# A change to a kernel

A Trainium2 kernel in raw Bass. Each change is traced through the code before it is run; then its result is given, and at the end why.

## The inputs

The reference program's inputs, by name, type and shape:

~~~text
L0_attn_x: float32 [2, 1024, 128]
L0_attn_miu_x: float32 [1, 1, 128]
L0_attn_lambda_: float32 [5, 1, 1, 128]
L0_attn_A_lora: float32 [128, 160]
L0_attn_B_lora: float32 [5, 32, 128]
L0_attn_td_miu: float32 [1, 1, 128]
L0_attn_td_A: float32 [128, 64]
L0_attn_td_B: float32 [64, 128]
L0_attn_u: float32 [2, 64]
L0_attn_Wr: float32 [128, 128]
L0_attn_Wk: float32 [128, 128]
L0_attn_Wv: float32 [128, 128]
L0_attn_Wg: float32 [128, 128]
L0_attn_Wo: float32 [128, 128]
L0_attn_gn_gamma: float32 [128]
L0_attn_gn_beta: float32 [128]
L0_ffn_router_w: float32 [128, 16]
L0_ffn_w1: float32 [16, 128, 256]
L0_ffn_b1: float32 [16, 256]
L0_ffn_w2: float32 [16, 256, 128]
L0_ffn_b2: float32 [16, 128]
L0_c: float32 [2, 128]
L0_wmod: float32 [128, 768]
L1_attn_Wq: float32 [128, 512]
L1_attn_Wk: float32 [128, 512]
L1_attn_Wv: float32 [128, 512]
L1_attn_Wo: float32 [512, 128]
L1_ffn_gate_w: float32 [8, 128]
L1_ffn_w1: float32 [8, 128, 704]
L1_ffn_w2: float32 [8, 704, 128]
L1_ffn_w3: float32 [8, 128, 704]
L1_c: float32 [2, 128]
L1_wmod: float32 [128, 768]
~~~

## The kernel

This version passes the check below. Parts that the changes do not touch are left out, as marked.

~~~python
from contextlib import ExitStack
import numpy as np
import concourse.bass as bass
from concourse import mybir
F32 = mybir.dt.float32
I32 = mybir.dt.int32
U32 = mybir.dt.uint32
ALU = mybir.AluOpType
ACT = mybir.ActivationFunctionType
AX = mybir.AxisListType
P = 128
BATCH, SEQ, C = 2, 1024, 128
CHUNKS = SEQ // P
TILES = BATCH * CHUNKS
LN_EPS = 1e-5
RW_HEADS, RW_DIM = 2, 64
LORA = 32
MIXES = 5
TD_RANK = 64
LEAF = 32
# ... lines 21 to 27 left out
BATCHES = ((0, 4), (4, 6), (6, 7), (7, 8))
W0 = 2 * F0 + 3
PAY0 = C
# ... lines 31 to 36 stand in the diff
TAIL1 = F1 - FULL1 * P
T1 = 256
ROUTED1 = CHUNKS - 1
# ... lines 40 to 51 left out
def shape_constants():
    i = np.arange(P)
    row, col = i[:, None], i[None, :]
    parts = {}
    parts["ident"] = (row == col)
# ... lines 57 to 66 stand in the diff
        leaf.append((s // (2 * m) == t // (2 * m)) & (s % (2 * m) < m) & (t % (2 * m) >= m))
    parts["leaf"] = np.concatenate(leaf, axis=1)
    parts["iota16"] = np.broadcast_to(np.arange(E0), (P, E0))
    parts["iota15"] = np.broadcast_to(np.arange(EXTRA0), (P, EXTRA0))
    parts["first16"] = np.broadcast_to(P * np.arange(E0), (P, E0))
    parts["full16"] = parts["first16"] + P
    parts["to_over16"] = OVER0 - parts["full16"]
    parts["iota_tile"] = np.broadcast_to(np.concatenate([np.arange(WIDE1), np.arange(NARROW1)]), (P, TABLE1))
    parts["pair"] = 2 * (row + SEQ * np.repeat(np.arange(BATCH), 2) - P) + np.tile(np.arange(2), BATCH)
    parts["base4"] = (row == 0) * CAP1 * np.arange(E1_LIVE)[None, :]
    parts["spare1"] = 2 * BATCH * SEQ + row + P * np.arange(2)[None, :]
    at, cols = {}, 0
    for name, a in parts.items():
        at[name] = (cols, cols + a.shape[1])
        cols += a.shape[1]
    return at, np.concatenate([np.asarray(a, np.float32) for a in parts.values()], axis=1)
CONST_AT, _ = shape_constants()
CONST_COLS = max(b for _, b in CONST_AT.values())
def bass_adaln_stack(nc, t, out):
    ctx = ExitStack()
    with ctx:
        def sb(name, shape, dt=F32):
            return ctx.enter_context(nc.sbuf_tensor(name, shape, dt))
        def sem(name):
            return ctx.enter_context(nc.semaphore(name))
        const = sb("const", [P, CONST_COLS])
        def cst(name):
            a, b = CONST_AT[name]
            return const[:, a:b]
# ... lines 96 to 101 left out
        quad = ctx.enter_context(nc.psum_tensor("quad", [P, 4, 512], F32))
        bank = [quad[:, i, :] for i in range(4)]
        bank.append(None)
        pair = ctx.enter_context(nc.psum_tensor("pair", [P, 1024], F32))
        bank[4] = ctx.enter_context(nc.psum_tensor("bank6", [P, 512], F32))
# ... lines 107 to 166 left out
def rwkv_phase(nc, t, const, x_sb, x_bc, eps_pow, mod_col, mod_row, bank, pair, cst, W0T, mv, rstd, W1, s_w1, s_w2,
               sbw_all, h_all, blank, s_fill, router, s_router, gate, s_gate1, wall, s_wall, mx, oh, idf, ends,
               slot, s_sent):
    with ExitStack() as ctx:
        def sb(name, shape, dt=F32):
            return ctx.enter_context(nc.sbuf_tensor(name, shape, dt))
        def sem(name):
            return nc.alloc_semaphore(name)
# ... lines 175 to 189 left out
        FIRST, NEXT, REST = (0, 1), (1, 4), (4, CHUNKS)
# ... lines 191 to 284 left out
        new = sb("r_new", [P, len(BATCHES), E0 + 1])
# ... lines 286 to 306 left out
        def _(sp):
# ... lines 308 to 338 left out
            sp.dma_start(staged[TAIL1:P, :, 2 * F1 + MAIN1:],
                         blank[TAIL1:P, 0:1, 0:C].to_broadcast([P - TAIL1, E1_LIVE, C])).then_inc(s_w2, 16)
            sp.dma_start(t["moe0_slots"][0:USED_ROWS, :].rearrange("(q p) n -> p q n", p=P),
                         blank[:, 0:1, 0:C].to_broadcast([P, USED_ROWS // P, C])).then_inc(s_slab, 16)
            sp.dma_start(wall[:, :, :], t["experts0"].rearrange("e p n -> p e n")).then_inc(s_wall, 16)
            slots = t["moe1_slots"].rearrange("(q k p) n -> k p q n", k=2, p=P)
            for k in range(2):
                sp.dma_start(slots[k], blank[:, k:k + 1, :].to_broadcast([P, SLOTS1 // T1, PAY])).then_inc(s_fill, 16)
# ... lines 347 to 360 left out
        def _(dve):
# ... lines 362 to 365 left out
            dve.memset(new[:, 0, 0:1], 0.0).then_inc(s_zero, 1)
# ... lines 367 to 381 left out
            def columns(layer):
                dve.wait_ge(s_cols, layer + 1)
                cols = bank[3][:, layer * 4:(layer + 1) * 4].rearrange("p (n b) -> p n b", n=2)
                for n in range(2):
                    dve.tensor_scalar(mod_col[:, layer, n, :], cols[:, n, :], float(n), None, ALU.add).then_inc(s_colv, 1)
# ... lines 387 to 400 left out
            def norm_rows_of(layer):
                dve.wait_ge(s_rows, 2 * layer + 2)
                srows = bank[4 + layer][:, :].rearrange("p (k b n) -> p k b n", k=2, b=BATCH)
                for k in range(2):
                    dve.tensor_scalar(sbw_all[:, layer, k], srows[:, k], float(k), None, ALU.add).then_inc(s_sbw, 1)
# ... lines 406 to 529 left out
                dve.tensor_tensor_scan(ends[:, k, :], cst("ones")[:, 0:E0 + 1], new[:, k, :], 0.0, ALU.mult,
                                       ALU.add).then_inc(s_place, 1)
# ... lines 532 to 635 left out
        def _(pool):
# ... lines 637 to 652 left out
            def shifts(c0, c1):
                done = 2 * ((FIRST, NEXT, REST).index((c0, c1)) - 1)
# ... lines 655 to 752 left out
        def _(act):
# ... lines 754 to 771 left out
            def norm(n):
                act.wait_ge(s_shift, 2 if n < NEXT[1] else 4)
                for b in range(BATCH):
                    c = n + b * CHUNKS
                    act.activation(xn[:, b, :], x_bc[:, b, n, :], ACT.Identity, bias=shift0[:, c:c + 1],
                                   scale=rstd[:, c:c + 1]).then_inc(s_xn, 1)
# ... lines 778 to 826 left out
            def step(i, q, prepare, tail):
# ... lines 828 to 852 left out
                if prepare:
                    act.wait_ge(s_ktT, i + 1)
                    act.activation(ktm[:, :, :], bank[4][:, 0:N].rearrange("p (b n) -> p b n", b=BATCH),
                                   ACT.Copy).then_inc(s_ktm, 1)
# ... lines 857 to 860 left out
                act.activation(att[0:64, :, 64:128], scores[0:64, :, 160:224], ACT.Copy).then_inc(s_off, 1)
                act.activation(att[0:32, :, 32:64], scores[0:32, :, 224:256], ACT.Copy).then_inc(s_off, 1)
                act.activation(att[64:96, :, 96:128], scores[64:96, :, 224:256], ACT.Copy).then_inc(s_off, 1)
# ... lines 864 to 873 left out
        def _(pe):
# ... lines 875 to 893 left out
            def lora(n):
                pe.wait_ge(s_xm, n + 1)
                pe.matmul(bank[1][:, 0:N], a_lora[:, 0:P], xm[:, :, :].rearrange(flat), start=True, stop=True)
                pe.matmul(bank[1][3 * LORA:4 * LORA, N:2 * N], a_lora[:, P:P + LORA], xm[:, :, :].rearrange(flat),
                          start=True, stop=True, tile_position=(0, 3 * LORA)).then_inc(s_lora, 1)
            def mix(n):
# ... lines 900 to 902 left out
                for f in range(4):
                    rows = slice(f * LORA, (f + 1) * LORA)
                    pe.matmul(mixed(f), b_pad[rows, f, :], lh[rows, :], start=True, stop=True,
                              tile_position=(f * LORA, 0))
                rows = slice(3 * LORA, 4 * LORA)
                pe.matmul(mixed(4), b_last[rows, :], lh4[rows, :], start=True, stop=True,
                          tile_position=(3 * LORA, 0)).then_inc(s_mix, 1)
# ... lines 910 to 947 left out
            def leaf_scores(slot, k_op, r_op):
                for u in range(4):
                    h, b = u // 2, u % 2
                    rows = slice(h * RW_DIM, (h + 1) * RW_DIM)
                    for k in range(4):
                        cols = slice(b * P + k * LEAF, b * P + (k + 1) * LEAF)
                        pe.matmul(pair[k * LEAF:(k + 1) * LEAF, u * 256 + slot * LEAF:u * 256 + (slot + 1) * LEAF],
                                  k_op[rows, cols], r_op[rows, cols], start=True, stop=True,
                                  tile_position=(h * RW_DIM, k * LEAF))
# ... lines 957 to 984 left out
            def first_rows(k):
                out, first, count, wide = blocks(k)
# ... lines 987 to 994 left out
            def ranks(k):
                out, first, count, wide = blocks(k)
# ... lines 997 to 1004 left out
            def step(i, q, prepare, tail):
# ... lines 1006 to 1055 left out
                for b in range(BATCH):
                    for h in range(RW_HEADS):
                        rows, at = slice(h * RW_DIM, (h + 1) * RW_DIM), (h * BATCH + b) * 256
                        last = pe.matmul(pair[0:64, at + 160:at + 224], kl[6][rows, b * P:b * P + 64],
                                         rl[6][rows, b * P + 64:b * P + 128], start=True, stop=True,
                                         tile_position=(h * RW_DIM, 0))
# ... lines 1062 to 1091 left out
                for b in range(BATCH):
                    for h in range(RW_HEADS):
                        cols = slice(h * RW_DIM, (h + 1) * RW_DIM)
                        last = pe.matmul(bank[5][cols, N + b * P + h * RW_DIM:N + b * P + (h + 1) * RW_DIM],
                                         ktm[:, b, cols], v_sb[:, b, cols], start=True, stop=True,
                                         tile_position=(0, h * RW_DIM), skip_group_check=True)
# ... lines 1098 to 1115 left out
def gather_results(pool, t, yt, slot, c, s_back):
    for b in range(BATCH):
        n = b * CHUNKS + c
        pool.indirect_dma_start(out=yt[:, n, :], out_offset=None, in_=t["moe0_slots"],
                                in_offset=bass.IndirectOffsetOnAxis(ap=slot[:, n:n + 1], axis=0)).then_inc(s_back[c], 16)
def expert_phase(nc, t, const, bank, cst, wall, s_wall, h_all, ends, s_sent, mx, gate,
                 gate_rows, s_gate, yt, weight, slot, s_back):
    with ExitStack() as ctx:
        def sb(name, shape, dt=F32):
            return ctx.enter_context(nc.sbuf_tensor(name, shape, dt))
        def sem(name):
            return nc.alloc_semaphore(name)
# ... lines 1128 to 1179 left out
        def _(act):
            act.wait_ge(s_grow, 1)
            act.activation(gate_rows[:, :, :], bank[6][:, 0:E1_LIVE * C].rearrange("p (e n) -> p e n", e=E1_LIVE),
                           ACT.Copy).then_inc(s_growc, 1)
            act.activation(weight[:, :], mx[:, :, 0], ACT.Exp, scale=-1.0).then_inc(s_exp, 1)
# ... lines 1185 to 1190 left out
        def _(dve):
            for k in range(len(BATCHES)):
                dve.tensor_tensor(le[:, :, k, :], ends[0:1, k, None, 1:].to_broadcast([1, EXTRA0, E0]),
                                  cst("iota15")[0:1, :, None].to_broadcast([1, EXTRA0, E0]), ALU.is_le).then_inc(s_step, 1)
# ... lines 1195 to 1262 left out
def layer1_phase(nc, t, const, x_sb, x_bc, eps_pow, sbw, mod_col, mod_row, quad, bank, pair, cst, hT_all, W, s_w1, s_w2,
                 s_fill, gate_rows, yt, weight, slot0, s_back, wall, h_all, out):
    with ExitStack() as ctx:
        def sb(name, shape, dt=F32):
            return ctx.enter_context(nc.sbuf_tensor(name, shape, dt))
        def sem(name):
            return nc.alloc_semaphore(name)
        PER = BATCH * GROUPS
        UNITS = CHUNKS * PER
        LAST = UNITS - PER
        D = HL_DIM
        H = range(HPG)
        J = range(GROUPS)
        qk = [sb(f"h_qk{k}", [P, 2, P]) for k in range(PER)]
# ... lines 1277 to 1287 stand in the diff
        s_zero, s_proj, s_qkv = sem("h_s_zero"), sem("h_s_proj"), sem("h_s_qkv")
        s_tok, s_kqt, s_ng, s_outc = sem("h_s_tok"), sem("h_s_kqt"), sem("h_s_ng"), sem("h_s_outc")
# ... lines 1290 to 1295 stand in the diff
        nmv = sb("g_mv", [P, BATCH, 2])
        nrstd = sb("g_rstd", [P, BATCH])
# ... lines 1298 to 1306 left out
        cum = sb("g_cum", [P, BATCH, E])
# ... lines 1308 to 1313 left out
        cnt_i = sb("g_cnt_i", [1, E], I32)
# ... lines 1315 to 1356 left out
        s_cnt, s_tab, s_table = sem("g_s_cnt"), sem("g_s_tab"), sem("g_s_table")
# ... lines 1358 to 1382 left out
        def unit(i, k, d):
            return i + (k + d) // PER, (k + d) % PER
        def live(i, k, d, last=UNITS):
            return not isinstance(i, int) or 0 <= i * PER + k + d < last
        def upto(n, most):
            return min(n, most) if isinstance(n, int) else n
        def filled(i, k):
            return upto(i * PER + k + 2, UNITS + 3)
        def steps(eng, step):
            step(0, -2)
            step(0, -1)
            for i in range(2):
                for k in range(PER):
                    step(i, k)
            for n in range(0, CHUNKS - 3):
                for k in range(PER):
                    step(n + 2, k)
            for k in range(PER + 3):
                step(CHUNKS - 1, k)
        USUAL = {"stats": 3, "normalise": 4, "logits": 5, "top2": 6, "rank": 7, "slots": PER}
        def routed(i, k, part):
            for m in (i - 2, i - 1, i):
                if 0 <= m < ROUTED1 and (i - 1 - m) * PER + k == USUAL[part]:
                    return m
# ... lines 1407 to 1412 stand in the diff
            return n * len(F) + f
        def halves(n):
# ... lines 1415 to 1422 left out
        def up_bank(n, f):
            return quad[:, block_of(n, f) % 4, :]
# ... lines 1425 to 1430 left out
        COUNT = (CHUNKS - 1, PER + 1)
        LATE = 3
        @block.tensor
        def _(pe):
# ... lines 1435 to 1442 left out
            pe.wait_ge(s_w1, 16 * 5)
            pe.sem_inc(s_qkv, 2)
# ... lines 1445 to 1453 stand in the diff
                b, j = q // GROUPS, q % GROUPS
                cols = slice(j * P, (j + 1) * P)
# ... lines 1456 to 1458 left out
                pe.wait_ge(s_qkv, (now + 3) * 2)
# ... lines 1460 to 1467 left out
            def token_major(i, k):
                now = i * PER + k
                pe.wait_ge(s_kqt, upto((now + 2) * 2, UNITS * 2 + 2))
                pe.wait_ge(s_ng, upto(now + 2, UNITS + 3))
                if k % GROUPS == 3 and live(i, k, -4):
                    pe.wait_ge(s_outc, i * BATCH + (k - 3) // GROUPS)
                last = None
                if live(i, k, 1):
                    q = unit(i, k, 1)[1]
                    pe.wait_ge(s_qkv, (now + 3) * 2)
                    pe.transpose(token[:, 0:P], qk[q][:, 1, :], cst("ident"))
# ... lines 1479 to 1489 stand in the diff
                if last is not None:
                    last.then_inc(s_tok, 1)
            def products(i, k):
                now = i * PER + k
                pe.wait_ge(s_mask, now + 2)
                last = None
# ... lines 1496 to 1536 stand in the diff
                pe.nop(nofuse=True)
# ... lines 1538 to 1574 stand in the diff
                if (i, k) == (CHUNKS - 1, PER + 1):
                    pe.wait_ge(s_mask, UNITS + 3)
                    up(0, 0)
                    up(0, 1)
                if (i, k) == (CHUNKS - 1, PER + 2):
                    up(0, 2)
                    up(0, 3)
                if live(i, k, 2):
                    project(i, k)
                if live(i, k, 1) or live(i, k, -1) or live(i, k, -3):
# ... lines 1585 to 1602 stand in the diff
                    pe.wait_ge(f_x[n % NB], n // NB * 16 + 16)
                else:
                    pe.wait_ge(r_h, CHUNKS * BATCH)
# ... lines 1606 to 1624 left out
            def down(n):
# ... lines 1626 to 1629 left out
                for k in range(halves(n)):
                    if n:
                        pe.wait_ge(f_y, before(n - 1) + min(k + 1, halves(n - 1)))
                    cols = slice(k * P, (k + 1) * P)
                    for f in range(FULL1):
                        pe.matmul(acc[k], hid[n % 2][:, f, cols], w[:, 2 * F1 + f * C:2 * F1 + (f + 1) * C],
                                  start=(f == 0), stop=False)
                    pe.matmul(acc[k], hid[n % 2][:, FULL1, cols], w[:, 2 * F1 + MAIN1:], start=False,
# ... lines 1638 to 1644 stand in the diff
                    up(n, 0)
                    up(n, 1)
                    down(n - 1)
# ... lines 1648 to 1655 left out
        def _(act):
            act.sem_inc(s_x, BATCH)
            def enter(c, b):
                act.wait_ge(p_turn, c * BATCH + b + 1)
                act.activation(hT_all[:, b * CHUNKS + c, :], entering(c, b), ACT.Identity, bias=mod_col[:, 1, 0, b:b + 1],
                               scale=mod_col[:, 1, 1, b:b + 1]).then_inc(p_hT, 1)
            for b in range(BATCH):
                enter(0, b)
            def step(i, k):
                now = i * PER + k
                if (i, k) == (CHUNKS - 1, PER):
                    turn(0)
                if (i, k) == (CHUNKS - 1, PER + 2):
                    act.activation(warm[:, :], cst("ones")[:, 0:1], ACT.Silu)
                    silu(0, 0)
                    silu(0, 1)
                if live(i, k, 2):
                    q = unit(i, k, 2)[1]
                    act.wait_ge(s_proj, now + 3)
                    act.activation(qk[q][:, :, :], proj[:, 0:2 * P].rearrange("p (k n) -> p k n", k=2),
                                   ACT.Copy).then_inc(s_qkv, 1)
                    act.activation(vt[q][:, :], proj[:, 2 * P:3 * P], ACT.Copy,
                                   scale=cst("decay_inv")[:, 0:1]).then_inc(s_qkv, 1)
                    if enters(i, k):
                        enter(*enters(i, k))
                if live(i, k, 1):
# ... lines 1682 to 1694 stand in the diff
                    act.wait_ge(s_tok, filled(i, k))
                    act.wait_ge(s_x, m * BATCH + (b + 1))
                    act.activation(added[b][:, :], token[:, 3 * P:4 * P], ACT.Copy,
                                   scale=cst("decay_out")[:, 0:1]).then_inc(s_outc, 1)
                if live(i, k, 0):
                    act.wait_ge(s_left, now + 1)
# ... lines 1701 to 1707 stand in the diff
                    weigh(m)
            def weigh(m):
                act.wait_ge(r_gap, m + 1)
                act.activation(eg[:, :], gap[:, :], ACT.Exp).then_inc(r_eg, 1)
            def turn(n):
                act.wait_ge(f_turn, n + 1)
                act.activation(x_of(n)[:, 0:halves(n) * P], turned[:, 0:halves(n) * P], ACT.Copy).then_inc(f_xT, 1)
# ... lines 1715 to 1733 left out
        def _(dve):
# ... lines 1735 to 1756 left out
            for k in range(PER):
                dve.memset(states[k][:, :], 0.0).then_inc(s_zero, 1)
            for q in range(2):
                dve.memset(hid[q][TAIL1:P, FULL1, :], 0.0).then_inc(f_blank, 1)
            dve.memset(lg[:, :, :], -3.0e38).then_inc(s_zero, 1)
# ... lines 1762 to 1768 stand in the diff
                for b in range(BATCH):
                    dve.bn_stats(nst[:, b, :], x_bc[:, b, bass.ds(m, 1), :]).then_inc(r_st, 1)
                dve.wait_ge(r_st, m * 4 + 2)
                dve.nop(nofuse=True)
# ... lines 1773 to 1791 left out
            def top2(m, count=True):
# ... lines 1793 to 1804 left out
                dve.tensor_tensor(oh[:, :, :, :],
                                  cst("iota16")[:, None, None, 0:E].to_broadcast([P, BATCH, 2, E]),
                                  idf[:, :, :, None].to_broadcast([P, BATCH, 2, E]), ALU.is_equal).then_inc(r_oh, 1)
# ... lines 1808 to 1812 left out
                dve.tensor_tensor(cum[:, 1, :], cum[:, 0, :], ohs[:, 0, :], ALU.add).then_inc(r_cum, 1)
            def ranked(m):
# ... lines 1815 to 1818 left out
                dve.tensor_tensor(place[:, :, :, :], oh[:, :, :, :],
                                  ranks.rearrange("p (b e) -> p b e", b=BATCH)[:, :, None, :]
                                  .to_broadcast([P, BATCH, 2, E]), ALU.mult).then_inc(r_place, 1)
            def slots(m):
# ... lines 1823 to 1825 left out
                dve.tensor_tensor(cum[:, 0, :], cum[:, 1, :], ohs[:, 1, :], ALU.add).then_inc(r_cum, 1)
# ... lines 1827 to 1830 left out
            def weights(m):
# ... lines 1832 to 1835 left out
                dve.reciprocal(pay[:, :, 0, C + 1], den[:, :]).then_inc(r_cw, 1)
                dve.wait_ge(r_cw, m * 3 + 2)
# ... lines 1838 to 1858 stand in the diff
                if m == EARLY_CHUNK:
                    early_table()
                for name, part in (("stats", stats), ("normalise", normalise), ("logits", logits), ("top2", top2)):
                    m = routed(i, k, name)
                    if m is not None:
                        part(m)
                a = 0 if live(i, k, 1) else 2
# ... lines 1866 to 1873 stand in the diff
                if 0 <= i < CHUNKS - 1 and k == 2:
# ... lines 1875 to 1881 stand in the diff
                dve.max(full_mx[:, :], full[:, :]).then_inc(s_full, 1)
                dve.wait_ge(s_full, 2)
# ... lines 1884 to 1887 left out
                dve.tensor_scalar(full_base[:, :], full_e[:, :], float(CAP1), None, ALU.mult).then_inc(s_full, 1)
                dve.tensor_tensor(full_oh[:, :], cst("iota16")[0:1, 0:E], full_e[:, 0:1].to_broadcast([1, E]),
# ... lines 1890 to 1892 left out
                dve.scalar_tensor_tensor(out=full_row[:, :], in0=cst("iota16")[0:1, 0:EARLY1], scalar=float(T1),
                                         in1=full_base[:, 0:1].to_broadcast([1, EARLY1]), op0=ALU.mult, op1=ALU.add)\
                    .then_inc(s_early, 1)
            def table():
# ... lines 1897 to 1901 left out
                dve.tensor_scalar(cnt_i[:, :], cnt_i[:, :], 7, None, ALU.logical_shift_right).then_inc(s_tab, 1)
                dve.wait_ge(s_tab, 4)
                dve.tensor_scalar(pairs_i[:, :], cnt_i[:, :], 1, None, ALU.logical_shift_right).then_inc(s_tab, 1)
                dve.tensor_copy(ends[:, :], cnt_i[:, :]).then_inc(s_tab, 1)
# ... lines 1906 to 1920 left out
                dve.tensor_tensor_scan(pair_ends[:, :], cst("ones")[0:1, 0:E], npair[:, :], 0.0, ALU.mult,
                                       ALU.add).then_inc(s_tab, 1)
                dve.wait_ge(s_tab, 10)
                dve.tensor_scalar(taken[:, 1:], pair_ends[:, :], float(WIDE1), None, ALU.min).then_inc(s_tab, 1)
# ... lines 1925 to 1932 left out
                dve.tensor_tensor_scan(ends[:, :], cst("ones")[0:1, 0:E], rest[:, :], 0.0, ALU.mult,
                                       ALU.add).then_inc(s_tab, 1)
# ... lines 1935 to 1947 left out
                dve.tensor_scalar(expert_of[:, :], te[:, :], float(E - 1), None, ALU.min).then_inc(s_tab, 1)
# ... lines 1949 to 1966 left out
                dve.tensor_scalar(row_of[:, wide], rt[:, wide], float(T1), None, ALU.mult).then_inc(s_tab, 1)
                dve.wait_ge(s_tab, 27)
                dve.tensor_scalar(row_of[:, narrow], rt[:, narrow], float(P), None, ALU.mult).then_inc(s_table, 1)
# ... lines 1970 to 2035 left out
        def _(pool):
# ... lines 2037 to 2055 left out
            def products(m):
                for b in range(BATCH):
                    pool.wait_ge(r_h, m * BATCH + (b + 1))
                    pool.tensor_tensor(gprod[:, b, :, :], gate_rows[:, :, :],
                                       pays[m % 2][:, b, 0:1, 0:C].to_broadcast([P, E, C]), ALU.mult).then_inc(r_gl, 1)
            def payload(m):
# ... lines 2062 to 2065 left out
                pool.tensor_scalar(pay[:, :, :, C], pay[:, :, :, C], float(4 * P), None, ALU.add).then_inc(r_pay, 1)
            def ready(m):
# ... lines 2068 to 2070 left out
                pool.nop(nofuse=True)
            def send(m, b, k):
                pay, slot = pays[m % 2], slots_of[m % 2]
                pool.indirect_dma_start(out=t["moe1_slots"], out_offset=bass.IndirectOffsetOnAxis(
                    ap=slot[:, b * 2 + k:b * 2 + k + 1], axis=0), in_=pay[:, b, k, :], in_offset=None)\
# ... lines 2076 to 2079 left out
            for q in range(2):
                pool.tensor_scalar(pays[q][:, :, :, C], cst("pair").rearrange("p (b k) -> p b k", b=BATCH),
                                   float(2 * P * (q - 1)), None, ALU.add).then_inc(s_gset, 1)
            pool.wait_ge(s_gset, 4)
            spread(0)
# ... lines 2085 to 2091 stand in the diff
                                        in_offset=bass.IndirectOffsetOnAxis(ap=slot0[:, n:n + 1], axis=0))\
                    .then_inc(s_back[c], 16)
            def chunk(i, first=2, last=False):
                if first >= 2:
# ... lines 2096 to 2100 left out
                if first >= 1:
# ... lines 2102 to 2155 left out
            for b in range(BATCH):
                part = slice(b * CHUNKS, b * CHUNKS + ROUTED1)
# ... lines 2158 to 2161 left out
                pool.tensor_tensor(back[b][:, :, 0, :], back[b][:, :, 0, :],
                                   mod_row[:, 1, 1, b:b + 1, :].to_broadcast([P, ROUTED1, C]), ALU.mult).then_inc(f_sum, 1)
                pool.wait_ge(f_sum, b * 3 + 2)
                pool.tensor_tensor(x_sb[:, part, :], x_sb[:, part, :], back[b][:, :, 0, :], ALU.add).then_inc(f_sum, 1)
        @block.sync
        def _(sp):
# ... lines 2168 to 2180 left out
            def load(n):
                s = halves(n)
                rows, at = (full_row, n) if n < EARLY1 else (row_of, entry(n))
                row = sp.value_load(rows[0:1, at:at + 1], min_val=0, max_val=SLOTS1 - s * P)
# ... lines 2185 to 2264 left out
~~~

## The check

Each version is built for the chip and then run in the instruction-level simulator with its race detector on. The run must end, and the outputs must be finite and agree with the reference within bounds. A version can fail by a data race, a semaphore race, a deadlock, NaN or inf, wrong values, a read of memory that it has not written, or a refusal by the build. The simulator fills memory that was never written with NaN and refuses most reads of bytes that still belong to an earlier tile.

## Change 1, to the kernel above

~~~diff
--- before.py
+++ after.py
@@ -31,6 +31,7 @@
 HL_HEADS, HL_DIM = 16, 32
 GROUPS = HL_HEADS * HL_DIM // P
 HPG = P // HL_DIM
+HL_SUB = 64
 GAMMA = 0.99
 E1, E1_LIVE, F1 = 8, 4, 704
 FULL1 = F1 // P
@@ -57,10 +58,12 @@
     parts["before"] = (row < col)
     parts["ones"] = np.ones((P, P))
     parts["head2"] = (row // RW_DIM == col // RW_DIM)
-    parts["causal"] = np.concatenate([row <= col, row < col, row <= col], axis=1)
+    early, late = row % HL_SUB, np.arange(HL_SUB)[None, :]
+    parts["causal"] = np.concatenate([early <= late, early < late, early <= late], axis=1)
     parts["decay_row"] = np.broadcast_to(GAMMA ** (col + 1.0), (P, P))
     parts["decay_out"] = GAMMA ** (row + 1.0)
     parts["decay_inv"] = GAMMA ** -(row + 1.0)
+    parts["decay_half"] = np.where(row < HL_SUB, 1.0, GAMMA ** P)
     s, t = row % LEAF, np.arange(LEAF)[None, :]
     leaf = [(s // 2 == t // 2) & (s <= t)]
     for m in (2, 4, 8, 16):
@@ -1277,11 +1280,13 @@
         vt = [sb(f"h_vt{k}", [P, P]) for k in range(PER)]
         kqt = [sb(f"h_kqt{k}", [P, 2, P]) for k in range(PER)]
         kg = [sb(f"h_kg{k}", [P, 2, P]) for k in range(PER)]
-        masked = [sb(f"h_masked{k}", [P, HPG, 3 * P]) for k in range(4)]
+        S = HL_SUB
+        masked = [sb(f"h_masked{k}", [P, HPG, 3 * S]) for k in range(4)]
         aT = [sb(f"h_aT{k}", [P, P]) for k in range(PER)]
         gT = [sb(f"h_gT{k}", [P, P]) for k in range(PER)]
         oT = [sb(f"h_oT{k}", [P, P]) for k in range(PER)]
         states = [sb(f"h_state{k}", [P, 3 * D]) for k in range(PER)]
+        mids = [sb(f"h_mid{k}", [P, 3 * D]) for k in range(4)]
         added = [sb(f"h_added{b}", [P, C]) for b in range(BATCH)]
         proj, token, left, right = pair[:, 0:512], pair[:, 512:1024], bank[4], bank[5]
         ranks = left[:, 3 * P + 8:3 * P + 8 + BATCH * E1_LIVE]
@@ -1290,6 +1295,7 @@
         s_row, s_mask, s_left, s_gc, s_oc = (sem("h_s_row"), sem("h_s_mask"), sem("h_s_left"), sem("h_s_gc"),
                                              sem("h_s_oc"))
         s_right, s_ac, s_st = sem("h_s_right"), sem("h_s_ac"), sem("h_s_st")
+        s_midkv, s_midg = sem("h_s_midkv"), sem("h_s_midg")
         s_gated, s_x = sem("h_s_gated"), sem("h_s_x")
         E = E1_LIVE
         nst = sb("g_st", [P, BATCH, 6])
@@ -1407,6 +1413,8 @@
             return None
         def head(h):
             return slice(h * D, (h + 1) * D)
+        def half(r):
+            return slice(r * S, (r + 1) * S)
         def beside(h):
             return (h + 1) % HPG
         def block_of(n, f):
@@ -1445,9 +1453,6 @@
             pe.sem_inc(s_kqt, 2)
             pe.sem_inc(s_ng, 3)
             pe.sem_inc(s_mask, 1)
-            pe.sem_inc(s_gc, 1)
-            pe.sem_inc(s_oc, 3)
-            pe.sem_inc(s_ac, 1)
             def project(i, k):
                 now = i * PER + k
                 m, q = unit(i, k, 2)
@@ -1479,11 +1484,13 @@
                     last = pe.transpose(token[:, P:2 * P], qk[q][:, 0, :], cst("ident"))
                 if live(i, k, -1):
                     q = unit(i, k, -1)[1]
-                    pe.wait_ge(s_gc, now + 1)
+                    pe.wait_ge(s_gc, now)
                     last = pe.transpose(token[:, 2 * P:3 * P], gT[q][:, :], cst("ident"))
                 if k % GROUPS == 2 and live(i, k, -3):
                     q = unit(i, k, -3)[1]
-                    pe.wait_ge(s_oc, now + 1)
+                    pe.wait_ge(s_oc, now - 2)
+                    if (i, k) == (CHUNKS - 1, PER + 2):
+                        pe.wait_ge(s_tab, 1)
                     for j in J:
                         last = pe.matmul(token[:, 3 * P:4 * P], oT[q - GROUPS + 1 + j][:, :], W["o"][:, j, :],
                                          start=(j == 0), stop=(j == GROUPS - 1))
@@ -1496,41 +1503,121 @@
                 if live(i, k, 1):
                     q = unit(i, k, 1)[1]
                     for a in range(2):
-                        for h in H:
-                            last = pe.matmul(quad[:, h, a * P:(a + 1) * P], qk[q][head(h), 1 - a, :],
-                                             qk[q][head(h), a, :], start=True, stop=True, tile_position=(h * D, 0))
+                        for r in range(2):
+                            for h in H:
+                                last = pe.matmul(quad[half(r), h, a * S:(a + 1) * S], qk[q][head(h), 1 - a, half(r)],
+                                                 qk[q][head(h), a, half(r)], start=True, stop=True,
+                                                 tile_position=(h * D, r * S))
                 if live(i, k, -1):
                     q = unit(i, k, -1)[1]
-                    pe.wait_ge(s_ac, now + 1)
-                    for h in H:
-                        last = pe.matmul(quad[:, h, 2 * P:3 * P], qk[q][head(h), 0, :], aT[q][head(h), :], start=True,
-                                         stop=True, tile_position=(h * D, 0))
+                    pe.wait_ge(s_ac, now)
+                    for r in range(2):
+                        for h in H:
+                            last = pe.matmul(quad[half(r), h, 2 * S:3 * S], qk[q][head(h), 0, half(r)],
+                                             aT[q][head(h), half(r)], start=True, stop=True,
+                                             tile_position=(h * D, r * S))
                 if last is not None:
                     last.then_inc(s_row, 1)
-            def from_states(i, k):
+            def banks_free(i, k):
                 now = i * PER + k
-                pe.wait_ge(s_gc, upto(now + 1, UNITS + 1))
-                pe.wait_ge(s_ac, upto(now + 1, UNITS + 1))
-                pe.wait_ge(s_oc, now + 1)
-                pe.wait_ge(s_st, upto(now + 6, UNITS))
+                if now >= 1:
+                    pe.wait_ge(s_gc, upto(now, UNITS))
+                    pe.wait_ge(s_ac, upto(now, UNITS))
+                if now >= 0:
+                    pe.wait_ge(s_midkv, upto(now + 1, UNITS))
+                if now >= 2:
+                    pe.wait_ge(s_midg, now - 1)
+                if now >= 3:
+                    pe.wait_ge(s_st, upto(now - 2, LAST))
+                    pe.wait_ge(s_oc, now - 2)
                 m = routed(i, k, "slots")
                 if m is not None:
                     pe.wait_ge(r_place, m * 2 + 1)
                 pe.nop(nofuse=True)
+            def chunk_left(i, k, r, part, first):
+                new = masked[(k - 1) % 4]
+                for h in H:
+                    k_op = kg[k][half(r), 1, head(h)] if part else vt[k][half(r), head(h)]
+                    last = pe.matmul(left[head(h), part * P + r * S:part * P + (r + 1) * S], k_op,
+                                     new[half(r), h, 0:S] if part else new[half(r), h, S:2 * S], start=first,
+                                     stop=True, tile_position=(r * S, h * D), skip_group_check=True)
+                return last
+            def chunk_right(i, k, r, part, first):
+                new, old = masked[(k - 1) % 4], masked[(k - 3) % 4]
+                q = unit(i, k, -2)[1]
+                for h in H:
+                    k_op = kg[q][half(r), 0, head(h)] if part else vt[q][half(r), head(h)]
+                    last = pe.matmul(right[head(beside(h)), half(r)], k_op,
+                                     old[half(r), h, 0:S] if part else new[half(r), h, 2 * S:3 * S], start=first,
+                                     stop=True, tile_position=(r * S, beside(h) * D), skip_group_check=True)
+                return last
+            def chunk_first(i, k):
+                for part in range(2):
+                    if live(i, k, 0):
+                        chunk_left(i, k, 0, part, part == 0)
+                    if live(i, k, -2):
+                        chunk_right(i, k, 1, part, part == 0)
+            def from_states(i, k):
+                now = i * PER + k
                 q = unit(i, k, -2)[1]
                 for part in range(2):
+                    for r in range(2):
+                        if live(i, k, 0):
+                            for h in H:
+                                of = mids[now % 4] if r else states[k]
+                                pe.matmul(left[head(h), part * P + r * S:part * P + (r + 1) * S],
+                                          of[head(h), D:2 * D] if part else of[head(h), 2 * D:3 * D],
+                                          qk[k][head(h), 1 - part, half(r)], start=False, stop=True,
+                                          tile_position=(h * D, h * D), skip_group_check=True)
+                        if live(i, k, -2):
+                            for h in H:
+                                of = mids[(now - 2) % 4] if r else states[q]
+                                pe.matmul(right[head(beside(h)), half(r)],
+                                          of[head(h), 0:D] if part else of[head(h), 2 * D:3 * D],
+                                          qk[q][head(h), 0, half(r)] if part else aT[q][head(h), half(r)],
+                                          start=False, stop=True, tile_position=(h * D, beside(h) * D),
+                                          skip_group_check=True)
+            def chunk_second(i, k):
+                now = i * PER + k
+                last_left, last_right = None, None
+                for part in range(2):
                     if live(i, k, 0):
-                        for h in H:
-                            pe.matmul(left[head(h), part * P:(part + 1) * P],
-                                      states[k][head(h), (0 if part else 2 * D):(D if part else 3 * D)],
-                                      qk[k][head(h), 1 - part, :], start=(part == 0), stop=False,
-                                      tile_position=(h * D, h * D), skip_group_check=True)
+                        last_left = chunk_left(i, k, 1, part, False)
                     if live(i, k, -2):
-                        for h in H:
-                            pe.matmul(right[head(beside(h)), 0:P],
-                                      states[q][head(h), (2 - part) * D:(3 - part) * D],
-                                      qk[q][head(h), 0, :] if part else aT[q][head(h), :], start=(part == 0),
-                                      stop=False, tile_position=(h * D, beside(h) * D), skip_group_check=True)
+                        last_right = chunk_right(i, k, 0, part, False)
+                near, far, done = live(i, k, 1), live(i, k, -1), live(i, k, -2, LAST)
+                if near:
+                    pe.wait_ge(s_kqt, (now + 3) * 2)
+                n, m, q = unit(i, k, 1)[1], unit(i, k, -1)[1], unit(i, k, -2)[1]
+                if near:
+                    for h in H:
+                        last_right = pe.matmul(right[head(h), P + D:P + 2 * D], kqt[n][half(0), 0, head(h)],
+                                               kg[n][half(0), 1, head(h)], start=now < 0, stop=True,
+                                               tile_position=(0, h * D), skip_group_check=True)
+                if done:
+                    for h in H:
+                        last_left = pe.matmul(left[head(h), 2 * P:2 * P + 2 * D], kqt[q][half(1), 0, head(h)],
+                                              kg[q][half(1), :, head(h)], start=False, stop=True,
+                                              tile_position=(S, h * D), skip_group_check=True)
+                if near:
+                    for h in H:
+                        last_right = pe.matmul(right[head(h), P + 2 * D:P + 3 * D], kqt[n][half(0), 1, head(h)],
+                                               vt[n][half(0), head(h)], start=False, stop=True,
+                                               tile_position=(0, h * D), skip_group_check=True)
+                if done:
+                    for h in H:
+                        last_left = pe.matmul(left[head(h), 2 * P + 2 * D:2 * P + 3 * D], kqt[q][half(1), 1, head(h)],
+                                              vt[q][half(1), head(h)], start=False, stop=True,
+                                              tile_position=(S, h * D), skip_group_check=True)
+                if last_left is not None:
+                    last_left.then_inc(s_left, 1)
+                if far:
+                    pe.wait_ge(s_ng, now + 3)
+                    for h in H:
+                        last_right = pe.matmul(right[head(h), P:P + D], kqt[m][half(0), 0, head(h)],
+                                               kg[m][half(0), 0, head(h)], start=False, stop=True,
+                                               tile_position=(0, h * D), skip_group_check=True)
+                last_right.then_inc(s_right, 1)
             def rank(m):
                 pe.wait_ge(r_ohs, m + 1)
                 pe.wait_ge(r_cum, m * 2 + 1)
@@ -1538,37 +1625,6 @@
                 pe.matmul(ranks, cst("before"), ohs[:, :, :].rearrange("p b e -> p (b e)"), start=True, stop=False)
                 pe.matmul(ranks, cst("ones"), cum[:, :, :].rearrange("p b e -> p (b e)"), start=False,
                           stop=True).then_inc(r_rank, 1)
-            def from_chunk(i, k):
-                new, old = masked[(k - 1) % 4], masked[(k - 3) % 4]
-                if live(i, k, 0):
-                    for h in H:
-                        pe.matmul(left[head(h), 0:P], vt[k][:, head(h)], new[:, h, P:2 * P], start=False,
-                                  stop=True, tile_position=(0, h * D), skip_group_check=True)
-                    for h in H:
-                        last = pe.matmul(left[head(h), P:2 * P], kg[k][:, 0, head(h)], new[:, h, 0:P], start=False,
-                                         stop=True, tile_position=(0, h * D), skip_group_check=True)
-                    last.then_inc(s_left, 1)
-                last = None
-                if live(i, k, -2):
-                    q = unit(i, k, -2)[1]
-                    for h in H:
-                        pe.matmul(right[head(beside(h)), 0:P], vt[q][:, head(h)], new[:, h, 2 * P:3 * P], start=False,
-                                  stop=False, tile_position=(0, beside(h) * D), skip_group_check=True)
-                    for h in H:
-                        last = pe.matmul(right[head(beside(h)), 0:P], kg[q][:, 1, head(h)], old[:, h, 0:P],
-                                         start=False, stop=True, tile_position=(0, beside(h) * D),
-                                         skip_group_check=True)
-                if live(i, k, -2, LAST):
-                    q = unit(i, k, -2)[1]
-                    for h in H:
-                        pe.matmul(right[head(h), P:P + 2 * D], kqt[q][:, 0, head(h)], kg[q][:, :, head(h)],
-                                  start=False, stop=True, tile_position=(0, h * D), skip_group_check=True)
-                    for h in H:
-                        last = pe.matmul(right[head(h), P + 2 * D:P + 3 * D], kqt[q][:, 1, head(h)],
-                                         vt[q][:, head(h)], start=False, stop=True, tile_position=(0, h * D),
-                                         skip_group_check=True)
-                if last is not None:
-                    last.then_inc(s_right, 1)
             def step(i, k):
                 if (i, k) == (CHUNKS - 1, PER):
                     turn(0)
@@ -1585,18 +1641,21 @@
                     token_major(i, k)
                 m = routed(i, k, "rank")
                 if m is not None:
-                    pe.wait_ge(s_ac, i * PER + k + 1)
+                    pe.wait_ge(s_ac, i * PER + k)
+                    pe.wait_ge(s_st, i * PER + k - 2)
                     rank(m)
                 if (i, k) == COUNT:
                     pe.wait_ge(r_cum, ROUTED1 * 2)
-                    pe.wait_ge(s_ac, UNITS + 1)
-                    pe.matmul(left[:, 3 * P:3 * P + E], cst("ones"), cum[:, 0, :], start=True,
+                    pe.wait_ge(s_ng, UNITS + 3)
+                    pe.matmul(token[:, 0:E], cst("ones"), cum[:, 0, :], start=True,
                               stop=True).then_inc(s_cnt, 1)
                 if live(i, k, 1) or live(i, k, -1) or live(i, k, -2):
                     products(i, k)
-                if live(i, k, 0) or live(i, k, -2):
+                if live(i, k, 1) or live(i, k, 0) or live(i, k, -2):
+                    banks_free(i, k)
+                    chunk_first(i, k)
                     from_states(i, k)
-                    from_chunk(i, k)
+                    chunk_second(i, k)
             def turn(n):
                 pe.wait_ge(f_xT, n)
                 if n < TILES1:
@@ -1638,7 +1697,10 @@
                               stop=True).then_inc(f_down, 1)
             steps(pe, step)
             pe.wait_ge(s_tab, 1)
-            pe.wait_ge(s_oc, UNITS + 3)
+            pe.wait_ge(s_oc, UNITS)
+            pe.wait_ge(s_ac, UNITS)
+            pe.wait_ge(s_st, LAST)
+            pe.wait_ge(s_midg, UNITS)
             pe.wait_ge(r_place, (ROUTED1 - 1) * 2 + 1)
             for n in range(NT):
                 if n:
@@ -1682,13 +1744,13 @@
                     q = unit(i, k, 1)[1]
                     act.wait_ge(s_tok, filled(i, k))
                     act.activation(kqt[q][:, :, :], token[:, 0:2 * P].rearrange("p (k n) -> p k n", k=2), ACT.Copy,
-                                   scale=GAMMA ** P).then_inc(s_kqt, 1)
-                    act.activation(kg[q][:, 0, :], token[:, 0:P], ACT.Copy,
+                                   scale=cst("decay_half")[:, 0:1]).then_inc(s_kqt, 1)
+                    act.activation(kg[q][:, 1, :], token[:, 0:P], ACT.Copy,
                                    scale=cst("decay_inv")[:, 0:1]).then_inc(s_kqt, 1)
                 if live(i, k, -1):
                     q = unit(i, k, -1)[1]
                     act.wait_ge(s_tok, filled(i, k))
-                    act.activation(kg[q][:, 1, :], token[:, 2 * P:3 * P], ACT.Copy, scale=-1.0).then_inc(s_ng, 1)
+                    act.activation(kg[q][:, 0, :], token[:, 2 * P:3 * P], ACT.Copy, scale=-1.0).then_inc(s_ng, 1)
                 if k % GROUPS == 2 and live(i, k, -3):
                     m, q = unit(i, k, -3)
                     b = q // GROUPS
@@ -1701,7 +1763,9 @@
                     act.activation(gT[k][:, :], left[:, 0:P], ACT.Copy).then_inc(s_gc, 1)
                 if live(i, k, -2):
                     q = unit(i, k, -2)[1]
-                    act.wait_ge(s_right, now - 1)
+                    act.wait_ge(s_right, now + 2)
+                    act.wait_ge(s_midkv, upto(now + 2, UNITS))
+                    act.wait_ge(s_midg, upto(now, UNITS))
                     act.activation(oT[q][:, :], right[:, 0:P], ACT.Copy).then_inc(s_oc, 1)
                 m = routed(i, k, "rank")
                 if m is not None:
@@ -1762,7 +1826,6 @@
             dve.memset(full[:, :], -1.0).then_inc(s_zero, 1)
             dve.tensor_copy(cum[:, 0, :], cst("base4")).then_inc(s_zero, 1)
             dve.wait_ge(s_zero, PER + 3)
-            dve.sem_inc(s_st, PER)
             centred(0)
             def stats(m):
                 dve.wait_ge(s_x, m * BATCH + 2 * BATCH)
@@ -1838,21 +1901,27 @@
                 dve.tensor_tensor(pay[:, :, 1, C + 1], eg[:, :], pay[:, :, 0, C + 1], ALU.mult).then_inc(r_cw, 1)
             def step(i, k):
                 now = i * PER + k
+                if live(i, k, 0) or live(i, k, -2):
+                    dve.wait_ge(s_right, now + 1)
+                if live(i, k, 0):
+                    dve.tensor_tensor(mids[now % 4][:, D:3 * D], states[k][:, D:3 * D], right[:, P + D:P + 3 * D],
+                                      ALU.add).then_inc(s_midkv, 1)
+                if live(i, k, -2):
+                    q = unit(i, k, -2)[1]
+                    dve.tensor_tensor(mids[(now - 2) % 4][:, 0:D], states[q][:, 0:D], right[:, P:P + D], ALU.add)\
+                        .then_inc(s_midg, 1)
                 if live(i, k, -1):
                     q = unit(i, k, -1)[1]
-                    dve.wait_ge(s_left, now)
-                    dve.wait_ge(s_gc, now + 1)
+                    dve.wait_ge(s_gc, now)
                     dve.tensor_tensor(aT[q][:, :], left[:, P:2 * P], cst("decay_row"), ALU.mult).then_inc(s_ac, 1)
-                if live(i, k, -3):
-                    dve.wait_ge(s_right, now - 2)
-                    dve.wait_ge(s_oc, now + 1)
                 m = routed(i, k, "slots")
                 if m is not None:
                     ranked(m)
                 if live(i, k, -3, LAST):
                     q = unit(i, k, -3)[1]
-                    dve.scalar_tensor_tensor(out=states[q][:, :], in0=states[q][:, :], scalar=GAMMA ** P,
-                                             in1=right[:, P:P + 3 * D], op0=ALU.mult, op1=ALU.add).then_inc(s_st, 1)
+                    dve.scalar_tensor_tensor(out=states[q][:, :], in0=mids[(now - 3) % 4][:, :], scalar=GAMMA ** P,
+                                             in1=left[:, 2 * P:2 * P + 3 * D], op0=ALU.mult, op1=ALU.add)\
+                        .then_inc(s_st, 1)
                 if m is not None:
                     slots(m)
                     weights(m)
@@ -1866,8 +1935,8 @@
                 z = 3 if live(i, k, -1) else 2
                 if live(i, k, 1) or live(i, k, -1):
                     dve.wait_ge(s_row, now + 2)
-                    dve.tensor_tensor(masked[k % 4][:, :, a * P:z * P], quad[:, :, a * P:z * P],
-                                      cst("causal")[:, None, a * P:z * P].to_broadcast([P, HPG, (z - a) * P]),
+                    dve.tensor_tensor(masked[k % 4][:, :, a * S:z * S], quad[:, :, a * S:z * S],
+                                      cst("causal")[:, None, a * S:z * S].to_broadcast([P, HPG, (z - a) * S]),
                                       ALU.mult).then_inc(s_mask, 1)
                 if 0 <= i < CHUNKS - 1 and k == 1:
                     join(i + 1)
@@ -1875,7 +1944,7 @@
                     centred(i + 1)
                 if (i, k) == COUNT:
                     dve.wait_ge(s_cnt, 1)
-                    dve.tensor_scalar(cnt_i[:, :], left[0:1, 3 * P:3 * P + E], float(P - 1), None, ALU.add)\
+                    dve.tensor_scalar(cnt_i[:, :], token[0:1, 0:E], float(P - 1), None, ALU.add)\
                         .then_inc(s_tab, 1)
             def early_table():
                 dve.wait_ge(s_full, 1)
@@ -2085,7 +2154,7 @@
             pool.wait_ge(s_fill, 32)
             gather_results(pool, t, yt, slot0, 1, s_back)
             def behind(i, k):
-                pool.wait_ge(s_right, i * PER + k - 1)
+                pool.wait_ge(s_right, i * PER + k + 2)
             def gather(c, b):
                 n = b * CHUNKS + c
                 pool.indirect_dma_start(out=yt[:, n, :], out_offset=None, in_=t["moe0_slots"],
~~~

### Trace

1. Hunks in order.
 - Constants: `HL_SUB = 64`; `causal` shrinks to three 64-wide masks; `decay_half` is added.
 - Buffers: `masked` becomes `[P, HPG, 192]`; four `mids` tiles and semaphores `s_midkv`, `s_midg` are new.
 - Presets on `s_gc`, `s_oc`, `s_ac`, `s_st` are removed, with wait counts shifted.
 - PE: `products` writes `quad` by halves. `banks_free`, `chunk_first`, a new `from_states` and `chunk_second` replace `from_states` and `from_chunk` on `left` = `bank[4]` and `right` = `bank[5]`. The count matmul moves from `left` to `token`.
 - ACT: `kqt` scaling, swapped `kg` planes, new waits before `oT`.
 - DVE: two adds into `mids`; the state update reads `mids` and `left`. Pool: `behind` waits three counts later.

2. Legality and space. `masked` falls from 4·384·4·4 = 24576 to 12288 bytes per partition, while `mids` adds 4·96·4 = 1536, so space shrinks. New DVE adds read one PSUM operand and one SBUF operand. `tile_position=(r * S, h * D)` matches operands starting at partition 0 or 64 and outputs starting at 32h. Nothing here is refused on the printed lines.

3. PER is 8, UNITS is 64, LAST is 56. Does `s_right` count correctly? `chunk_second` runs for now = -1 to 65 and ends with `last_right.then_inc(s_right, 1)`. At -1 the near block supplies `last_right`; at 64 the far block does, and at 65 `chunk_right` does. After step now the count is now + 2. DVE waits now + 1 (the prior step), ACT's `oT` waits now + 2 (its own step). Both are reachable.

4. Do the mid waits form a cycle? At now = 0 PE waits `s_midkv` 1. DVE step 0 issues that add after `s_right` 1, given by PE step -1. At now = 10 PE waits `s_gc` 10, `s_ac` 10, `s_midkv` 11, `s_midg` 9, `s_st` 8, `s_oc` 8. ACT step 9 produces `s_gc` 10 before its `oT`. DVE step 10 yields `s_midkv` 11, `s_midg` 9, `s_ac` 10 and `s_st` 8, all ahead of its `s_row` wait. ACT step 9's `oT` waits `s_right` 11, `s_midkv` 11 and `s_midg` 9: PE step 9 and the head of DVE step 10. At the end, `oT` at now = 65 waits `s_midg` 64, which DVE step 65 reaches. The order is acyclic.

5. Bank conflicts on `right`: DVE reads it first, then `oT` after `s_midkv`, and PE returns after `s_oc`, `now - 2`. On `left`: `gT`, then `aT` behind `s_gc`, then the state update in DVE order; PE returns behind `s_ac` and `s_st`. The `ranks` read of `left` is behind PE's prior step, and PE waits `r_place` in `banks_free`. Different row tiles reach one bank × quadrant of `left` in sequence (`chunk_left` at rows 0, then `from_states` at rows h·32). The Trainium skill warns that different row tiles writing one bank can collide on silicon; whether the simulator reports back-to-back cases is not shown, so this stays an open, lesser risk.

6. The `token` count matmul at now = 65 waits `s_ng` 67, that is 3 + 64, so ACT has read all transposes. The next `token` write, at PER + 2, waits `s_tab` 1. Closed by that added wait.

7. `mids` reuse: slot now % 4 is written at now, read by PE at now and now + 2, and by the DVE update at now + 3; rewritten at now + 4 after `s_right` now + 5. The g third is written at now + 2. DVE's own read-after-write is covered because PE waited on both semaphores before the `s_right` that DVE waits for.

8. Written bits on `left`. For each live unit, `chunk_left(i, k, 0, 0, True)` clears the whole bank's bits in quadrant h. The r = 0 part-1 columns, both r = 1 column groups and 256:352 then overwrite on their first write and accumulate after. `done` implies `live(i, k, 0)`, so the clear always precedes it. `rank` clears bits earlier in the step and harms no data.

9. Written bits on `right`. From now = 2, `chunk_right(i, k, 1, 0, True)` clears every quadrant, since `beside(h)` permutes all four. Before that the only clear is the near block's `start=now < 0`. Which steps does it cover? `live(0, -2, 1)` is false, so it fires only at now = -1. There `right[head(h), 160:192]` is overwritten with unit 0's product and its bits set; columns 192:224 follow with `start=False` on clear bits, overwriting and setting theirs.

10. At now = 0, `near` is true (unit 1) and `live(0, 0, -2)` is false, so no `chunk_right` runs. `start=now < 0` is False. Does anything else clear `right` in between? The step's other PE writes are to `proj` and `token` (the `pair` tensor), `quad` and `left`; none touches bank[5]. The bits at 160:224 are still set, and the Trainium skill says a matmul without `first_mm` adds where the bit is set. Thus unit 1's first-half products are added onto unit 0's. DVE reading the bank changes no bits, by the same rule.

11. At now = 1 the same happens for unit 2: the columns hold units 0 + 1 + 2. Columns 128:160, written by `far`, are first written here on clear bits and are right. At now = 2 the clear finally comes, so unit 3 onward is correct.

12. Consequence: DVE step 1 forms `mids[1]` from `states[1]` = 0 plus unit 0 and unit 1; step 2 forms `mids[2]` from three units. PE reads these for the second half (`of = mids[now % 4] if r`) of `left` and `right`, and the update `GAMMA ** P` × mids carries 0.276 of the surplus into `states[1]` and `states[2]` for the next chunk. These are unrelated head groups' products of ordinary size, all finite, and every access is ordered. `skip_group_check=True` is set on these matmuls.

13. Weighing: semaphores and space close. The one certain fault on every schedule is `start=now < 0`, which omits now = 0 and now = 1, where no `chunk_right` has cleared the bank. A row-tile conflict is possible but not shown. The expected result is a run that ends with finite, wrong outputs for head groups 1 and 2 of batch 0.

Verdict before the run: it gives wrong values (chance of passing: 6 in 100).

### Result

The version failed with a data race.

~~~text
PsumBankConflict: PSUM bank conflict (core 0): PE WRITE(bank6) and the earlier PE WRITE(bank6) both use PSUM bank 6, partitions 0-31, and nothing orders them: the earlier instruction is PE instruction #1423 and engine PE is only synchronized with PE instructions through #1397. PSUM collision: two Tensor Engine matmuls from different row tiles (stationary operands at SBUF partitions 0 and 64, tiling mode 64x32) write the same PSUM bank quadrant (partitions 0-31 and 0-31) without ordering. The PE array runs different row tiles of one tiling mode concurrently; on trn2 this is NRT error 1004 (PSUM_COLLISION) at 4 or more fp32 columns per matmul and silently wrong sums at 1-2 columns.
Prior Instruction I-4729 :  PE Matmult out=[dt.float32@bank6_set+128:[[512, 32], [1, 64]]] in=[dt.float32@h_masked3_set:[[768, 64], [1, 64]], dt.float32@h_kg0_set+128:[[256, 64], [1, 32]]] start_tensor_calc=False stop_tensor_calc=True tile_size=(64, 32) tile_position=(0, 0) 
Current Instruction I-4749 :  PE Matmult out=[dt.float32@bank6_set+64:[[512, 32], [1, 64]]] in=[dt.float32@h_masked3_set+49216:[[768, 64], [1, 64]], dt.float32@h_vt0_set+8192:[[128, 64], [1, 32]]] start_tensor_calc=False stop_tensor_calc=True tile_size=(64, 32) tile_position=(64, 0) 
~~~

## Trying a fix

Prior I-4729 is `chunk_left` with r=0, part 1, h=0: `bank6_set+128`, tile (0, 0), issued by `chunk_first`. Current I-4749 is r=1, part 0, h=0: `bank6_set+64`, tile (64, 0), in `chunk_second`. Three `chunk_left` matmuls and the 16 of `from_states` lie between, with no wait. Splitting the contraction into `half(r)` rows created the two row tiles. `right` has the same slip in reverse, 64 then 0. A PE completion count between the two functions orders both banks, while `banks_free` orders successive steps. Two further slips are mended. Step 10's `start=now < 0` must cover now = 0 and 1. The rank wait at now = 63 asks `s_st` for 61, but only LAST = 56 state updates exist.

~~~diff
--- before.py
+++ after.py
@@ -1297,4 +1297,5 @@
         s_right, s_ac, s_st = sem("h_s_right"), sem("h_s_ac"), sem("h_s_st")
         s_midkv, s_midg = sem("h_s_midkv"), sem("h_s_midg")
+        s_begun = sem("h_s_begun")
         s_gated, s_x = sem("h_s_gated"), sem("h_s_x")
         E = E1_LIVE
@@ -1553,9 +1554,12 @@
                 return last
             def chunk_first(i, k):
+                last = None
                 for part in range(2):
                     if live(i, k, 0):
-                        chunk_left(i, k, 0, part, part == 0)
+                        last = chunk_left(i, k, 0, part, part == 0)
                     if live(i, k, -2):
-                        chunk_right(i, k, 1, part, part == 0)
+                        last = chunk_right(i, k, 1, part, part == 0)
+                if last is not None:
+                    last.then_inc(s_begun, 1)
             def from_states(i, k):
                 now = i * PER + k
@@ -1581,4 +1585,6 @@
                 now = i * PER + k
                 last_left, last_right = None, None
+                if now >= 0:
+                    pe.wait_ge(s_begun, now + 1)
                 for part in range(2):
                     if live(i, k, 0):
@@ -1593,5 +1599,5 @@
                     for h in H:
                         last_right = pe.matmul(right[head(h), P + D:P + 2 * D], kqt[n][half(0), 0, head(h)],
-                                               kg[n][half(0), 1, head(h)], start=now < 0, stop=True,
+                                               kg[n][half(0), 1, head(h)], start=now < 2, stop=True,
                                                tile_position=(0, h * D), skip_group_check=True)
                 if done:
@@ -1643,5 +1649,5 @@
                 if m is not None:
                     pe.wait_ge(s_ac, i * PER + k)
-                    pe.wait_ge(s_st, i * PER + k - 2)
+                    pe.wait_ge(s_st, upto(i * PER + k - 2, LAST))
                     rank(m)
                 if (i, k) == COUNT:
~~~

`chunk_first` increments once at each now from 0 to 65, so `s_begun` is now + 1 when `chunk_second` waits, and only completed matmuls satisfy it. Nothing is awaited at now = -1. The early clears on `right` follow `s_midkv`, and the capped `s_st` wait is reachable. One more semaphore is needed, whose budget is not printed; numerical or ordering faults in left-out lines remain the main risk. Chance of passing: 82 in 100.

The patched version passed the check.

The run confirms that the patched version passes the check; it was not run on a chip. The patch cures the row-tile fault: `s_begun` makes `chunk_second` wait for completed `chunk_first` matmuls. It gives up any overlap between the two, and one count covers both banks. The changes to `start` and to the rank wait were not tested alone, so neither is proven by the run.

## Why change 1 failed

The deciding rule, stated by the message and by the Trainium skill's PSUM page, is that different row tiles of one tiling mode must not write one bank quadrant at the same time; software must order them. Before the change `from_chunk` read all 128 rows at row tile 0, and `from_states` used one row tile per quadrant.

The rule for `right`, from the same page, is that a matmul without `first_mm` adds where the written bit is set, so unless the first matmul of a new sum itself has `first_mm`, its columns need clear bits before it, or data that is zero. The rule for the rank wait is that its count may not exceed the semaphore's final total.

At 64 fp32 columns a real overlap means error 1004 on trn2. Whether the two matmuls would overlap in time, with 19 others between them, is not settled by any run.

The trace in hindsight. Step 5 touched the hazard and set it aside. It named "`chunk_left` at rows 0, then `from_states` at rows h·32", but not the r = 1 call that `chunk_second` makes on the same quadrant. It treated issue in sequence as a lesser risk, though the synchronization is left to software and no wait stands between the calls.

The second fault, in steps 9 to 12, holds by the code; no run shows it alone. Step 12's clause "every access is ordered" was false, since nothing ordered the two row tiles. The patched version clears at now = 0 and 1 as well.

Step 4 finds no cycle in the waits it lists, but it left out `pe.wait_ge(s_st, i * PER + k - 2)` before `rank`, which the change added. For m = 6 it runs at i = 7, k = 7 and can never be met: by the code a hang, which no run shows. So step 13's "semaphores and space close" was false, and so were its "one certain fault" and its expected run that ends with wrong outputs. The patched version bounds the wait with `upto`.

To carry over. When full-height matmuls are split into row tiles, list for each PSUM bank and quadrant the row tile and tiling mode of every write, and look for a completion wait between different row tiles of one mode. When a semaphore preset is removed or a wait is added, recount each wait against the final total.
